# A change to a kernel

A Trainium2 kernel in raw Bass. Each change is traced through the code before it is run; then its result is given, and at the end why.

## The inputs

From the reference program:

~~~python
kernel_name = 'mk_xattn_ffn_d1_seqx_r4_db1f3e'
~~~

The reference program's inputs, by name, type and shape:

~~~text
x: float32 [32, 112, 512]
ctx_2048: float32 [32, 375, 512]
L0_xattn_q_w: float32 [512, 512]
L0_xattn_q_b: float32 [512]
L0_xattn_k_w: float32 [512, 512]
L0_xattn_k_b: float32 [512]
L0_xattn_v_w: float32 [512, 512]
L0_xattn_v_b: float32 [512]
L0_xattn_k_img_w: float32 [512, 512]
L0_xattn_k_img_b: float32 [512]
L0_xattn_v_img_w: float32 [512, 512]
L0_xattn_v_img_b: float32 [512]
L0_xattn_o_w: float32 [512, 512]
L0_xattn_o_b: float32 [512]
L0_xattn_norm_q_w: float32 [512]
L0_xattn_norm_k_w: float32 [512]
L0_xattn_norm_k_img_w: float32 [512]
L0_ffn_w_router: float32 [512]
L0_ffn_wq: float32 [512, 2048]
L0_ffn_bq: float32 [2048]
L0_ffn_wk: float32 [512, 1024]
L0_ffn_bk: float32 [1024]
L0_ffn_wv: float32 [512, 1024]
L0_ffn_bv: float32 [1024]
L0_ffn_wo: float32 [2048, 512]
L0_ffn_w_gate: float32 [512, 2048]
L0_ffn_w_up: float32 [512, 2048]
L0_ffn_w_down: float32 [2048, 512]
L0_ffn_ln1_w: float32 [512]
L0_ffn_ln2_w: float32 [512]
~~~

## The kernel

This version passes the check below. Parts that the changes do not touch are left out, as marked.

~~~python
from contextlib import ExitStack
import concourse.bass as bass
from concourse import mybir
ACT = mybir.ActivationFunctionType
ALU = mybir.AluOpType
AX = mybir.AxisListType
F32 = mybir.dt.float32
F32R = mybir.dt.float32r
BF16 = mybir.dt.bfloat16
B, L, D = 32, 112, 512
IMG, CTX = 257, 375
TXT = CTX - IMG
NH, HD = 16, 32
P = 128
KC = D // P
# ... lines 16 to 21 left out
CTXC = TXT + IMG_MAIN
TOK_ROWS = (L, TXT, P, P)
KEY_AT = (None, 0, TAIL + 1, TAIL + 1 + P)
LN_EPS, RMS_EPS = 1e-5, 1e-6
SCALE = HD ** -0.5
CTX_PARTS = (slice(0, TXT), slice(TXT, CTXC))
CHUNKS = [(0, CHUNK_C), (CHUNK_C, P), (CHUNK_C + P, P)]
TOPK = max(1, int(L * 0.125))
S = B * TOPK
NC = S // L
BPC = B // NC
FH, FKV, FD = 16, 8, 128
FF = 2048
FC = FF // P
FSCALE = FD ** -0.5
HALF = FD // 2
# ... lines 38 to 40 left out
def build(nc, t, out):
    with ExitStack() as ctx:
        def sb(name, shape, dt=F32):
            return ctx.enter_context(nc.sbuf_tensor(name, shape, dt))
        def sem(name):
            return ctx.enter_context(nc.semaphore(name))
        ps = ctx.enter_context(nc.psum_tensor("ps", [P, 8, 512], F32))
        bank0, bank1 = ps[:, 0, :], ps[:, 1, :]
        vtail_dram = nc.dram_tensor("vtail_dram", (B, D), F32, kind="Internal").ap()
        xh_dram = nc.dram_tensor("xh_dram", (B * L, 2 * D), F32, kind="Internal").ap()
        score_dram = nc.dram_tensor("score_dram", (B, L), F32, kind="Internal").ap()
        ident = sb("ident", [P, P])
        ln_eps = sb("ln_eps", [P, 1])
        rms_eps = sb("rms_eps", [P, 1])
        neg_half = sb("neg_half", [P, 1])
        wr = sb("wr", [L, D])
        rank = sb("rank", [L, B])
        later = sb("later", [L, L], BF16)
        slot_far = sb("slot_far", [L, TOPK])
        token_no = sb("token_no", [L, 1])
        token_base = sb("token_base", [L, NC])
        phase1 = ExitStack()
        def p1(name, shape, dt=F32):
            return phase1.enter_context(nc.sbuf_tensor(name, shape, dt))
        W = ["k", "q", "k_img", "v_img", "v", "o"]
        w_hi, w_lo = {}, {}
        for w in W:
            w_hi[w] = p1(f"w_{w}_hi", [P, KC, D], F32R)
            w_lo[w] = p1(f"w_{w}_lo", [P, KC, D], F32R)
# ... lines 70 to 73 left out
        q_bias, k_bias, ki_bias = (p1(n, [P, D]) for n in ("q_bias", "k_bias", "ki_bias"))
        w_txt = p1("w_txt", [P, D])
        w_img = p1("w_img", [P, D])
        out_bias = p1("out_bias", [L, D])
# ... lines 78 to 83 left out
        x_in = p1("x_in", [L, D])
# ... lines 85 to 92 left out
        proj = p1("proj", [P, 4, D + 1])
        nq_row = proj[:, 3, 0:D]
        sq_junk = p1("sq_junk", [P, D + 1], BF16)
# ... lines 96 to 101 left out
        v_txt = p1("v_txt", [CHUNK_C, D])
        v_last = p1("v_last", [CHUNK_C, D])
        v_a = p1("v_a", [P, D])
        v_b = p1("v_b", [P, D])
# ... lines 106 to 115 left out
        stage = prob_flat[:, 0:4 * D].rearrange("p (a n) -> p a n", a=2)
        vbias_cols = prob_flat[:, 4 * D:4 * D + KC * L].rearrange("p (c l) -> p c l", c=KC)
        ctx_tail = prob_flat[:, 4 * D + KC * L:4 * D + KC * (L + B)].rearrange("p (c b) -> p c b", c=KC)
# ... lines 119 to 121 left out
        o_space = p1("o_space", [P, D])
# ... lines 123 to 126 left out
        xh = p1("xh", [L, 2, D])
# ... lines 128 to 132 left out
        out_sb = p1("out_sb", [L, D])
# ... lines 134 to 139 left out
        ring_lo = [sb(f"ring_lo{j}", [P, 4 * FF], F32R) for j in range(3)]
        def parts(rings):
            whole = [r[:].rearrange("p (c n) -> p c n", c=KC) for r in rings]
            half = [rings[1][:, 2 * FF * e:2 * FF * (e + 1)].rearrange("p (c n) -> p c n", c=KC) for e in range(2)]
            return whole[0], half[0], half[1], whole[0], whole[1], rings[2][:].rearrange("p (c n) -> p c n", c=FC)
# ... lines 145 to 148 left out
        fvec = sb("fvec", [P, FH + FKV + 2 * KC])
        bv_row = sb("bv_row", [L, FKV * FD])
        tok = sb("tok", [L, NC], mybir.dt.int32)
        xh_sel = sb("xh_sel", [L, NC, 2, D])
        sel_score = sb("sel_score", [L, NC])
        gate_e = sb("gate_e", [L, NC])
        gate = sb("gate", [L, NC])
        keep = xh_sel[:, :, 0, :]
        sums = sb("sums", [L, NC])
        rstd = sb("rstd", [L, NC])
        under_hT = ExitStack()
        over_hT = under_hT.enter_context(nc.sbuf_tensor("over_hT", [P, KC, S], F32))
        under_hT.close()
        hT_hi = sb("hT_hi", [P, KC, S], F32R)
        over_normed = ExitStack()
        hT_lo = over_normed.enter_context(nc.sbuf_tensor("hT_lo", [P, KC, S], F32R))
        over_normed.close()
        normed = sb("normed", [L, NC, D])
        cos = sb("cos", [P, S])
        sin = sb("sin", [P, S])
        topk = ExitStack()
        def tk(name, shape, dt=F32):
            return topk.enter_context(nc.sbuf_tensor(name, shape, dt))
        chosen = tk("chosen", [L, B], BF16)
        before = tk("before", [L, B])
# ... lines 174 to 178 left out
        qT = qk.enter_context(nc.sbuf_tensor("qT", [P, FH, S], F32))
        kT = qk.enter_context(nc.sbuf_tensor("kT", [P, FKV, S], F32))
        qk.close()
        attnT = qT
        mlp = ExitStack()
        m_prod = mlp.enter_context(nc.sbuf_tensor("m_prod", [P, 2, S], F32))
        m_hi = mlp.enter_context(nc.sbuf_tensor("m_hi", [P, 2, S], F32R))
        m_lo = mlp.enter_context(nc.sbuf_tensor("m_lo", [P, 2, S], F32R))
        down_hi = mlp.enter_context(nc.sbuf_tensor("down_hi", [P, 3, D], F32R))
        mlp.enter_context(nc.sbuf_tensor("mlp_gap", [P, FH * S - 6 * S - 3 * D], F32))
        gate_up_hi = mlp.enter_context(nc.sbuf_tensor("gate_up_hi", [P, 3, 2, KC, P], F32R))
        mlp.close()
        sb("qk_space", [P, (FH + FKV) * S])
        over_vals = ExitStack()
        head_hi = over_vals.enter_context(nc.sbuf_tensor("head_hi", [P, 4, KC, FD], F32R))
        over_vals.close()
# ... lines 195 to 209 stand in the diff
        piece_hi, piece_lo = sem("piece_hi"), sem("piece_lo")
        vecs_ready = sem("vecs_ready")
        pro_full, pro_done, vtail_stored = sem("pro_full"), sem("pro_done"), sem("vtail_stored")
        ctx_loaded, ctx_hi_done, ctx_lo_done = sem("ctx_loaded"), sem("ctx_hi_done"), sem("ctx_lo_done")
        x_loaded, ln1_step, ln1_fixed = sem("x_loaded"), sem("ln1_step"), sem("ln1_fixed")
        xn_ready, xT_hi_done = sem("xn_ready"), sem("xT_hi_done")
        b0_full, b0_done, b1_full, b1_done = sem("b0_full"), sem("b0_done"), sem("b1_full"), sem("b1_done")
        xT_full, xT_lo_done = sem("xT_full"), sem("xT_lo_done")
        sq_done, rms_inv, q_scaled = sem("sq_done"), sem("rms_inv"), sem("q_scaled")
        scaled, turned, k_hi_done, kq_done = sem("scaled"), sem("turned"), sem("k_hi_done"), sem("kq_done")
        tail_step, tail_scaled, tail_turned = sem("tail_step"), sem("tail_scaled"), sem("tail_turned")
        tail_hi_done, tail_ready = sem("tail_hi_done"), sem("tail_ready")
# ... lines 222 to 226 left out
        st_full, exp_done = sem("st_full"), sem("exp_done")
        pv_full, norm_step, pv_done = sem("pv_full"), sem("norm_step"), sem("pv_done")
        oT_hi_done, oT_lo_done, xres_loaded, xres_ready = sem("oT_hi_done"), sem("oT_lo_done"), sem("xres_loaded"), sem("xres_ready")
        ln2_step, ln2_fixed, h_ready = sem("ln2_step"), sem("ln2_fixed"), sem("h_ready")
        rows_ready, passed = sem("rows_ready"), sem("passed")
        score_ready, out_ready = sem("score_ready"), sem("out_ready")
        xh_stored, out_stored, score_stored = sem("xh_stored"), sem("out_stored"), sem("score_stored")
        topk_loaded, score_row_loaded, fvec_loaded = sem("topk_loaded"), sem("score_row_loaded"), sem("fvec_loaded")
        rope_loaded = sem("rope_loaded")
        ring_loaded = [sem(f"ring_loaded{j}") for j in range(3)]
        rank_step, rank_done, chosen_ready, before_full, hot_ready = sem("rank_step"), sem("rank_done"), sem("chosen_ready"), sem("before_full"), sem("hot_ready")
        tok_full, tok_ready, rope_full, rope_ready = sem("tok_full"), sem("tok_ready"), sem("rope_full"), sem("rope_ready")
# ... lines 239 to 245 stand in the diff
        attn_full, attn_ready = sem("attn_full"), sem("attn_ready")
        mid_full, mid_ready = sem("mid_full"), sem("mid_ready")
        mlp_full, silu_exp, silu_step, hid_ready = sem("mlp_full"), sem("silu_exp"), sem("silu_step"), sem("hid_ready")
        down_full, sum_ready, final_ready, scattered = sem("down_full"), sem("sum_ready"), sem("final_ready"), sem("scattered")
        gate_step, gate_exp, consts2 = sem("gate_step"), sem("gate_exp"), sem("consts2")
        hT_hi_done, w_hi_done, w_lo_done = sem("hT_hi_done"), sem("w_hi_done"), sem("w_lo_done")
        gate_up_hi_done, gate_up_lo_done = sem("gate_up_hi_done"), sem("gate_up_lo_done")
        down_hi_done, down_lo_done, down_step = sem("down_hi_done"), sem("down_lo_done"), sem("down_step")
        m_hi_done, m_lo_done = sem("m_hi_done"), sem("m_lo_done")
        block = ctx.enter_context(nc.Block())
        def slot1(n, k):
# ... lines 257 to 270 left out
        def head_weights(h):
            if h < FH + FKV:
                w, lo, cols = (wq, wq_lo, slice(h * FD, (h + 1) * FD)) if h < FH else (wk, wk_lo, slice((h - FH) * FD, (h - FH + 1) * FD))
                return w[:, :, cols], lo[:, :, cols], head_hi[:, h % 4]
            cols = slice(512 * (h - FH - FKV), 512 * (h - FH - FKV + 1))
            return wv[:, :, cols], wv_lo[:, :, cols], wv_hi[:, :, cols]
        @block.sync
        def _(sp):
# ... lines 279 to 298 left out
            def pre():
# ... lines 300 to 303 left out
                def load_rows(names, loaded):
                    for dst, name in names:
                        sp.dma_start(dst, t[name].partition_broadcast(dst.shape[0])).then_inc(loaded, 16)
# ... lines 307 to 320 left out
                load_rows(((out_bias[:], "o_b"), (wr[:], "w_router")), out_rows_loaded)
                for dst, name in ((slot_far, "slot_far"), (token_no, "token_no"), (token_base, "token_base")):
                    sp.dma_start(dst[:], t[name]).then_inc(topk_loaded, 16)
# ... lines 324 to 353 left out
            for dst, name in ((cos_tab, "cos_tab"), (sin_tab, "sin_tab")):
                sp.dma_start(dst[:], t[name]).then_inc(rope_loaded, 16)
            sp.dma_start(fvec[:], t["fvec"]).then_inc(fvec_loaded, 16)
            sp.dma_start(bv_row[:], t["bv"].partition_broadcast(L)).then_inc(fvec_loaded, 16)
# ... lines 358 to 366 left out
        def _(pool):
            def split_ctx(n):
                for part, cols in enumerate(CTX_PARTS):
                    pool.wait_ge(ctx_hi_done, 2 * n + part + 1)
                    nc.gpsimd.tensor_tensor(ctx_lo[:, :, cols], ctx_raw[:, :, cols], ctx_hi[:, :, cols].bitcast(F32), ALU.subtract).then_inc(ctx_lo_done, 1)
            def normalise_x(m):
                pool.wait_ge(ln1_step, 2 * m + 2)
                nc.gpsimd.tensor_tensor(ln1_var[:], ln1_mv[:, 1:2], ln_eps[0:L], ALU.add).then_inc(ln1_fixed, 1)
# ... lines 375 to 378 left out
                nc.gpsimd.tensor_scalar(ln1_shift[:], ln1_mv[:, 0:1], ln1_rstd[:], -1.0, ALU.mult, ALU.mult).then_inc(ln1_fixed, 1)
                pool.wait_ge(ln1_fixed, 3 * m + 3)
                pool.sem_inc(passed, 1)
                nc.gpsimd.tensor_scalar(xn[:], x_in[:], ln1_rstd[:], ln1_shift[:], ALU.mult, ALU.add).then_inc(xn_ready, 1)
            def normalise_h(p):
                pool.wait_ge(ln2_step, 2 * p + 2)
                nc.gpsimd.tensor_tensor(ln2_var[:], ln2_mv[:, 1:2], ln_eps[0:L], ALU.add).then_inc(ln2_fixed, 1)
# ... lines 386 to 389 left out
                nc.gpsimd.tensor_scalar(ln2_shift[:], ln2_mv[:, 0:1], ln2_rstd[:], -1.0, ALU.mult, ALU.mult).then_inc(ln2_fixed, 1)
                pool.wait_ge(ln2_fixed, 3 * p + 3)
                pool.sem_inc(passed, 1)
                nc.gpsimd.tensor_scalar(xh[:, 1], xh[:, 0], ln2_rstd[:], ln2_shift[:], ALU.mult, ALU.add).then_inc(h_ready, 1)
# ... lines 394 to 396 left out
            def output(p):
                pool.wait_ge(score_ready, p + 1)
                nc.gpsimd.tensor_tensor(out_sb[:], xh[:, 0], xh[:, 1], ALU.add).then_inc(out_ready, 1)
            def residual(i):
                pool.wait_ge(xres_loaded, 16 * i + 16)
                nc.gpsimd.tensor_tensor(xh[:, 0], xh[:, 0], out_bias[:], ALU.add).then_inc(xres_ready, 1)
            def pre():
# ... lines 404 to 415 left out
                nc.gpsimd.memset(proj[:, :, D:D + 1], (RMS_EPS * D) ** 0.5)
# ... lines 417 to 433 left out
                nc.gpsimd.tensor_tensor(rstd1[0:B, 4:5], sq_sum[0:B, 4:5], rms_eps[0:B], ALU.add).then_inc(tail_step, 1)
# ... lines 435 to 456 left out
                    inverse_rms(n, 3)
            over_batches(pool, pre, body)
            normalise_h(B - 1)
            output(B - 1)
            def weights_lo(h):
                pool.wait_ge(w_hi_done, h + 1)
                w, lo, hi = head_weights(h)
                nc.gpsimd.tensor_tensor(lo, w, hi.bitcast(F32), ALU.subtract).then_inc(w_lo_done, 1)
            for h in range(4):
                weights_lo(h)
            pool.wait_ge(tok_ready, 1)
# ... lines 468 to 474 stand in the diff
            nc.gpsimd.affine_select(out=causal[:], in_=causal[:], compare_op=ALU.is_ge, fill=MASKED, base=0,
# ... lines 476 to 483 stand in the diff
                    cols = slice(j * P, (j + 1) * P)
                    last = nc.gpsimd.tensor_tensor(lo[:, :, cols], w[:, :, cols], gate_up_hi[:, j % 3, e].bitcast(F32), ALU.subtract)
                last.then_inc(gate_up_lo_done, 1)
            gate_up_rest(0)
            gate_up_rest(1)
            for j in range(FC):
                if j + 2 < FC:
                    gate_up_rest(j + 2)
                pool.wait_ge(down_hi_done, j + 1)
                nc.gpsimd.tensor_tensor(w_down_lo[:, j, :], w_down[:, j, :], down_hi[:, j % 3].bitcast(F32), ALU.subtract).then_inc(down_lo_done, 1)
            for c in range(NC):
                pool.wait_ge(final_ready, c + 1)
                nc.gpsimd.indirect_dma_start(out.rearrange("b l d -> (b l) d"), bass.IndirectOffsetOnAxis(ap=tok[:, c:c + 1], axis=0),
                                             keep[:, c], None).then_inc(scattered, 16)
            pool.wait_ge(scattered, 16 * NC)
        @block.scalar
        def _(act):
            def split_ctx(n, part):
                cols = CTX_PARTS[part]
                if part == 0:
                    act.wait_ge(ctx_loaded, 16 * n + 16)
                nc.scalar.activation(ctx_hi[:, :, cols], ctx_raw[:, :, cols], ACT.Copy).then_inc(ctx_hi_done, 1)
            def x_hi(n):
                act.wait_ge(xT_full, n + 1)
                nc.scalar.activation(xT_hi[:], ps[:, 6, 0:KC * L].rearrange("p (c l) -> p c l", c=KC), ACT.Copy).then_inc(xT_hi_done, 1)
            def squares(n, k):
# ... lines 510 to 514 left out
                nc.scalar.activation(sq_junk[0:rows], proj[0:rows, k, :], ACT.Square, scale=D ** -0.5,
                                     accum_out=sq_sum[0:rows, k:k + 1]).then_inc(sq_done, 1)
            def scale_q(n):
                act.wait_ge(rms_inv, 4 * n + 1)
                nc.scalar.activation(proj[0:L, 0, 0:D], proj[0:L, 0, 0:D], ACT.Copy, scale=rstd1[0:L, 0:1]).then_inc(q_scaled, 1)
            def split_kq(n):
                act.wait_ge(turned, 4 * n + 1)
                q_turned = ps[:, 2, 0:NG * L].rearrange("p (g l) -> p g l", g=NG)
                nc.scalar.activation(q_hi[:], q_turned, ACT.Copy)
                nc.scalar.activation(q_all[:], q_turned, ACT.Copy)
                for k in range(1, 4):
                    rows = TOK_ROWS[k]
                    cols = slice(KEY_AT[k], KEY_AT[k] + rows)
                    k_turned = ps[:, 2 + k, 0:KC * rows].rearrange("p (c l) -> p c l", c=KC)
                    act.wait_ge(turned, 4 * n + k + 1)
                    nc.scalar.activation(k_hi[:, :, cols], k_turned, ACT.Copy)
                    last = nc.scalar.activation(k_all[:, :, cols], k_turned, ACT.Copy)
                last.then_inc(kq_done, 1)
            def turn_top(i, e):
                act.wait_ge(top_full, 2 * i + e + 1)
                nc.scalar.activation(topT[e][:], ps[:, 7, e * L:(e + 1) * L], ACT.Copy).then_inc(topT_ready, 1)
            def exps(i, g):
# ... lines 537 to 539 left out
                nc.scalar.activation(prob[0:CHUNK_C, g % 2, 0, :].rearrange("p (j q) -> p j q", j=GH),
                                     ps[0:CHUNK_C, 2:6, 0:L], ACT.Exp).then_inc(exp_done, 1)
                nc.scalar.activation(prob[:, g % 2, 1:3, :].rearrange("p c (j q) -> p j c q", j=GH),
                                     ps[:, 2:6, L:3 * L].rearrange("p j (c q) -> p j c q", c=2), ACT.Exp).then_inc(exp_done, 1)
            def value_image(n, k):
                full, done, slot, bank, dst = ((b0_full, b0_done, 4 * n + 2, bank0, v_a), (b1_full, b1_done, slot1(n, 2), bank1, v_b))[k]
# ... lines 546 to 548 left out
                nc.scalar.activation(dst[:], bank, ACT.Copy).then_inc(done, 1)
            def value_text(i):
                act.wait_ge(b0_full, 4 * i + 4)
                nc.scalar.activation(v_txt[0:TXT], bank0[0:TXT], ACT.Copy).then_inc(b0_done, 1)
            def o_hi(i):
                act.wait_ge(pv_done, 4 * i + 4)
                nc.scalar.activation(oT_hi[:], oT, ACT.Copy).then_inc(oT_hi_done, 1)
            def pre():
# ... lines 557 to 559 left out
                def piece(j):
                    act.wait_ge(piece_loaded[j % 2], 16 * (j // 2) + 16)
                    nc.scalar.activation(w_hi[W[j // 2]][:, 2 * (j % 2):2 * (j % 2) + 2, :],
                                         stage[:, j % 2, :].rearrange("p (c o) -> p c o", c=2), ACT.Copy).then_inc(piece_hi, 1)
# ... lines 564 to 569 left out
                nc.scalar.activation(k_tail_hi[:], ctx_tail, ACT.Copy).then_inc(tail_split, 1)
# ... lines 571 to 581 left out
                nc.scalar.activation(sq_junk[0:B, 0:D], tail_proj, ACT.Square, scale=D ** -0.5, accum_out=sq_sum[0:B, 4:5]).then_inc(tail_step, 1)
# ... lines 583 to 585 left out
                nc.scalar.activation(xT_hi[:], vbias_cols, ACT.Copy).then_inc(bias_split, 1)
# ... lines 587 to 589 left out
                nc.scalar.activation(k_tail_hi[:], ps[:, 7, 0:KC * B].rearrange("p (c b) -> p c b", c=KC), ACT.Copy).then_inc(tail_hi_done, 1)
# ... lines 591 to 622 left out
            def token_roots(k):
                act.wait_ge(sums_ready, k + 1)
                nc.scalar.activation(rstd[:], sums[:], ACT.Sqrt, bias=rms_eps[0:L], scale=1.0 / D).then_inc(root_ready, 1)
            def hT_scaled(k, at):
                act.wait_ge(fvec_loaded, 32)
                for kc in range(KC):
                    act.wait_ge(hT_full, KC * k + kc + 1)
                    nc.scalar.activation(hT_hi[:, kc, :], ps[:, 4 + kc, 0:S], ACT.Copy, scale=fvec[:, at + kc:at + kc + 1]).then_inc(hT_hi_done, 1)
            def weights_hi(h):
                act.wait_ge(ring_loaded[0 if h < FH else 1], 16 if h < FH else 32)
                if 4 <= h < FH + FKV:
                    act.wait_ge(head_full, h - 3)
                if h >= FH + FKV:
                    act.wait_ge(head_full, FH)
                w, _, hi = head_weights(h)
# ... lines 638 to 657 stand in the diff
                h = k // NC
                if c == 0 and h >= 2:
                    act.wait_ge(attn_full, h - 1)
                nc.scalar.activation(probT[h % 2][:, 0:c + 1, c * L:(c + 1) * L],
                                     ps[0:L, 4 + k % 2, 0:(c + 1) * L].rearrange("t (b q) -> t b q", b=c + 1), ACT.Copy).then_inc(pT_ready, 1)
            for k in range(FH * NC + LAG):
                if k < FH * NC:
                    c = k % NC
                    n_keys = (c + 1) * L
                    act.wait_ge(top_ready, k + 1)
                    if k > LAG:
                        act.wait_ge(pT_full, k - LAG)
                    nc.scalar.activation(prob2[:, k % (LAG + 1), 0:n_keys], ps[0:L, c, 0:n_keys], ACT.Exp, bias=neg_top[:, c:c + 1],
                                         accum_out=prob_sum[:, c:c + 1]).then_inc(prob_ready, 1)
                if k >= LAG:
                    turn_evac(k - LAG)
            def gate_up_rounded(j):
                if j >= 3:
                    act.wait_ge(mlp_full, j - 2)
                for e, w in enumerate((w_gate, w_up)):
                    last = nc.scalar.activation(gate_up_hi[:, j % 3, e], w[:, :, j * P:(j + 1) * P], ACT.Copy)
                last.then_inc(gate_up_hi_done, 1)
            def hidden_rounded(j):
                act.wait_ge(hid_ready, j + 1)
# ... lines 682 to 687 stand in the diff
            gate_up_rounded(0)
            gate_up_rounded(1)
            token_roots(1)
            hT_scaled(1, FH + FKV + KC)
            for j in range(FC):
                if j + 2 < FC:
                    gate_up_rounded(j + 2)
                act.wait_ge(mlp_full, j + 1)
                if j >= 2:
                    act.wait_ge(hid_ready, j - 1)
                nc.scalar.activation(silu_e[:, j % 2, :], ps[:, 2 * (j % 2), 0:S], ACT.Exp, scale=-1.0).then_inc(silu_exp, 1)
                if j:
# ... lines 700 to 704 left out
                nc.scalar.activation(down_hi[:, j % 3], w_down[:, j, :], ACT.Copy).then_inc(down_hi_done, 1)
            hidden_rounded(FC - 1)
        @block.vector
        def _(dve):
# ... lines 709 to 718 left out
            def add_bias(n, k):
                rows, bias = TOK_ROWS[k], (q_bias, k_bias, ki_bias, ki_bias)[k]
                full, done, bank, slot = proj_slot(n, k)
                dve.wait_ge(full, slot + 1)
                nc.vector.tensor_tensor(proj[0:rows, k, 0:D], bank[0:rows], bias[0:rows], ALU.add).then_inc(done, 1)
            def scale_k(n, k):
                rows = TOK_ROWS[k]
                dve.wait_ge(rms_inv, 4 * n + k + 1)
                nc.vector.scalar_tensor_tensor(proj[0:rows, k, 0:D], proj[0:rows, k, 0:D], rstd1[0:rows, k:k + 1],
                                               (w_txt if k == 1 else w_img)[0:rows], ALU.mult, ALU.mult).then_inc(scaled, 1)
# ... lines 729 to 739 left out
            def normalise(i, g):
                dve.wait_ge(pv_full, 4 * i + g + 1)
                bank = ps[:, 6 + g % 2, 0:4 * L].rearrange("p (k q) -> p k q", k=4)
                nc.vector.reciprocal(rec[:], bank[:, 2:4]).then_inc(norm_step, 1)
                dve.wait_ge(norm_step, 8 * i + 2 * g + 1)
                nc.vector.tensor_tensor(o_two[:], bank[:, 0:2], rec[:], ALU.mult).then_inc(norm_step, 1)
# ... lines 746 to 748 left out
                nc.vector.tensor_tensor(oT[:, g], o_two[:, 0], o_two[:, 1], ALU.add).then_inc(pv_done, 1)
# ... lines 750 to 752 left out
            def add_residual(p):
                dve.wait_ge(b1_full, o_slot(p) + 1)
                dve.wait_ge(xres_ready, p + 1)
                nc.vector.tensor_tensor(xh[:, 0], bank1[0:L], xh[:, 0], ALU.add).then_inc(b1_done, 1)
# ... lines 757 to 762 left out
            def ranks(q):
                dve.wait_ge(score_row_loaded, 16 * q + 16)
                nc.vector.scalar_tensor_tensor(equal, score_row[:], score_now[:], later[:], ALU.is_equal, ALU.mult).then_inc(rank_step, 1)
                dve.wait_ge(rank_step, q + 1)
                nc.vector.scalar_tensor_tensor(equal, score_row[:], score_now[:], equal, ALU.is_ge, ALU.subtract,
                                               accum_out=rank[:, bass.ds(q, 1)]).then_inc(rank_done, 1)
            def score(p):
                dve.wait_ge(h_ready, p + 1)
                dve.wait_ge(out_stored, 16 * p + 16)
                nc.vector.scalar_tensor_tensor(score_junk[:], xh[:, 1], 1.0, wr[:], ALU.mult, ALU.mult,
                                               accum_out=score_now[:]).then_inc(score_ready, 1)
            def pre():
# ... lines 775 to 799 left out
                nc.vector.scalar_tensor_tensor(w_txt[:], nq_row, SCALE, w_txt[:], ALU.mult, ALU.mult)
                nc.vector.scalar_tensor_tensor(w_img[:], nq_row, SCALE, w_img[:], ALU.mult, ALU.mult).then_inc(rows_ready, 1)
# ... lines 802 to 807 left out
                nc.vector.tensor_tensor(tail_proj, ps[0:B, 7, :], ki_bias[0:B], ALU.add).then_inc(pro_done, 1)
# ... lines 809 to 814 left out
                nc.vector.scalar_tensor_tensor(tail_proj, tail_proj, sq_sum[0:B, 4:5], w_img[0:B], ALU.mult, ALU.mult).then_inc(tail_scaled, 1)
# ... lines 816 to 818 left out
                nc.vector.tensor_tensor(vbias_cols, vecs[:, 0, :].unsqueeze(2).to_broadcast([P, KC, L]),
                                        vecs[:, 1, :].unsqueeze(2).to_broadcast([P, KC, L]), ALU.add).then_inc(vecs_ready, 1)
# ... lines 821 to 828 left out
                nc.vector.tensor_tensor(out_bias[:], ps[0:L, 7, :], out_bias[:], ALU.add).then_inc(rows_ready, 1)
# ... lines 830 to 877 left out
            nc.vector.scalar_tensor_tensor(before[:], chosen[:], -FAR, ps[0:L, 0, 0:B], ALU.mult, ALU.add).then_inc(rank_step, 1)
# ... lines 879 to 882 left out
            nc.vector.tensor_tensor(tok[:], ps[0:L, 1, 0:NC], token_base[:], ALU.add).then_inc(tok_ready, 1)
            def normalise_tokens(k, src):
                dve.wait_ge(root_ready, k + 1)
                nc.vector.reciprocal(rstd[:], rstd[:]).then_inc(rstd_ready, 1)
                dve.wait_ge(rstd_ready, k + 1)
                for c in range(NC):
                    nc.vector.tensor_scalar(normed[:, c], src(c), rstd[:, c:c + 1], None, ALU.mult).then_inc(normed_ready, 1)
            for c in range(NC):
                dve.wait_ge(gathered[c], 16)
                last = nc.vector.scalar_tensor_tensor(normed[:, c], xh_sel[:, c, 1], 1.0, xh_sel[:, c, 1], ALU.mult, ALU.mult,
                                                      accum_out=sums[:, c:c + 1])
            last.then_inc(sums_ready, 1)
            dve.wait_ge(sums_ready, 1)
            normalise_tokens(0, lambda c: xh_sel[:, c, 1])
            def hT_rest(k, at):
                dve.wait_ge(hT_full, KC * k + KC)
                dve.wait_ge(fvec_loaded, 32)
                for kc in range(KC):
                    dve.wait_ge(hT_hi_done, KC * k + kc + 1)
# ... lines 902 to 942 stand in the diff
                nc.vector.reciprocal(prob_sum[:, c:c + 1], prob_sum[:, c:c + 1]).then_inc(inv_ready, 1)
                dve.wait_ge(inv_ready, k + 1)
                part = prob2[:, k % (LAG + 1), 0:(c + 1) * L]
                nc.vector.tensor_scalar(part, part, prob_sum[:, c:c + 1], None, ALU.mult).then_inc(prob_scaled, 1)
            for k in range(FH * NC + LAG + 3):
                c = k % NC
                if k < FH * NC:
                    dve.wait_ge(att_full, k + 1)
                    nc.vector.tensor_reduce(neg_top[:, c:c + 1], ps[0:L, c, 0:(c + 1) * L], AX.X, ALU.max, negate=True).then_inc(top_ready, 1)
                if 1 <= k <= FH * NC:
                    scale_probs(k - 1)
                h = (k - LAG - 2) // NC - 1
# ... lines 955 to 960 stand in the diff
            for c in range(NC):
                dve.wait_ge(mid_ready, c + 1)
                last = nc.vector.scalar_tensor_tensor(normed[:, c], x_mid[:, c], 1.0, x_mid[:, c], ALU.mult, ALU.mult,
                                                      accum_out=sums[:, c:c + 1])
            last.then_inc(sums_ready, 1)
            dve.wait_ge(sums_ready, 2)
            normalise_tokens(1, lambda c: x_mid[:, c])
            hT_rest(1, FH + FKV + KC)
            def hidden_rest(j):
                dve.wait_ge(m_hi_done, j + 1)
                if j >= 2:
                    dve.wait_ge(down_step, j - 1)
                nc.vector.tensor_tensor(m_lo[:, j % 2, :], m_prod[:, j % 2, :], m_hi[:, j % 2, :].bitcast(F32), ALU.subtract).then_inc(m_lo_done, 1)
            for j in range(FC):
                e = silu_e[:, j % 2, :]
                g, u = (ps[:, 2 * (j % 2) + a, 0:S] for a in range(2))
                dve.wait_ge(silu_exp, j + 1)
                nc.vector.tensor_scalar(e, e, 1.0, None, ALU.add).then_inc(silu_step, 1)
                dve.wait_ge(silu_step, 3 * j + 1)
                nc.vector.reciprocal(e, e).then_inc(silu_step, 1)
                dve.wait_ge(silu_step, 3 * j + 2)
                nc.vector.tensor_tensor(silu_g[:, j % 2, :], g, e, ALU.mult).then_inc(silu_step, 1)
                dve.wait_ge(silu_step, 3 * j + 3)
                nc.vector.tensor_tensor(m_prod[:, j % 2, :], u, silu_g[:, j % 2, :], ALU.mult).then_inc(hid_ready, 1)
# ... lines 985 to 987 left out
            dve.wait_ge(gate_step, NC + 4)
            for c in range(NC):
                dve.wait_ge(down_full, c + 1)
                nc.vector.tensor_tensor(x_mid[:, c], ps[0:L, 4 + c, :], x_mid[:, c], ALU.add).then_inc(sum_ready, 1)
                dve.wait_ge(sum_ready, c + 1)
                nc.vector.scalar_tensor_tensor(keep[:, c], x_mid[:, c], gate[:, c:c + 1], keep[:, c], ALU.mult, ALU.add).then_inc(final_ready, 1)
        @block.tensor
        def _(pe):
            def mm3(o_, a_hi, a_lo, b_hi, b_lo, start, stop):
                nc.tensor.matmul(o_, a_hi, b_hi, start=start, stop=False)
                nc.tensor.matmul(o_, a_hi, b_lo, start=False, stop=False)
                return nc.tensor.matmul(o_, a_lo, b_hi, start=False, stop=stop)
            def project(o_, a_hi, a_lo, cols, w, chunks=range(KC)):
                for kc in chunks:
                    last = mm3(o_, a_hi[:, kc, cols], a_lo[:, kc, cols], w_hi[w][:, kc, :], w_lo[w][:, kc, :], kc == 0, kc == KC - 1)
# ... lines 1003 to 1016 left out
            def keys(n, k):
                cols, w, rows = ((slice(0, TXT), "k", TXT), (slice(TXT, TXT + P), "k_img", P), (slice(TXT + P, CTXC), "k_img", P))[k]
# ... lines 1019 to 1022 left out
                project(bank[0:rows], ctx_hi, ctx_lo, cols, w).then_inc(full, 1)
# ... lines 1024 to 1032 left out
            def values(n, k):
                cols, w, rows = ((slice(TXT, TXT + P), "v_img", P), (slice(TXT + P, CTXC), "v_img", P), (slice(0, TXT), "v", TXT))[k]
                full, done, slot, bank = ((b0_full, b0_done, 4 * n + 2, bank0), (b1_full, b1_done, slot1(n, 2), bank1), (b0_full, b0_done, 4 * n + 3, bank0))[k]
                pe.wait_ge(done, slot)
                project(bank[0:rows], ctx_hi, ctx_lo, cols, w).then_inc(full, 1)
# ... lines 1038 to 1041 left out
            def scores(i, g):
# ... lines 1043 to 1047 left out
                for j in range(GH):
                    head = slice(HD * j, HD * (j + 1))
                    last = nc.tensor.matmul(ps[0:L, 2 + j, 0:NKEY], q_hi[head, g, :], k_hi[head, g, :], start=True, stop=True)
# ... lines 1051 to 1056 left out
            def scores_T(i, g):
# ... lines 1058 to 1063 left out
                for c, (at, rows) in enumerate(CHUNKS):
                    cols = slice(at, at + rows)
                    out_cols = slice(c * L, (c + 1) * L)
                    pick = pick_c if c == 0 else pick_img
                    for j in range(GH):
                        head = slice(HD * j, HD * (j + 1))
                        nc.tensor.matmul(ps[0:rows, 2 + j, out_cols], k_all[head, g, cols], q_all[head, g, :], start=True, stop=False)
                    for j in range(GH):
                        head = slice(HD * j, HD * (j + 1))
                        last = nc.tensor.matmul(ps[0:rows, 2 + j, out_cols], pick[head, g, :], topT[g // 2][head, :], start=False, stop=True)
                last.then_inc(st_full, 1)
            def weighted_values(i, g, n):
# ... lines 1076 to 1087 left out
                for slot, terms in enumerate(sources):
                    for e, (left, c, rows) in enumerate(terms):
                        for j in range(GH):
                            h = GH * g + j
                            cols = slice(HD * h, HD * (h + 1)) if slot < 2 else slice(0, HD)
                            last = nc.tensor.matmul(ps[HD * j:HD * (j + 1), bank, slot * L:(slot + 1) * L], left[0:rows, cols],
# ... lines 1094 to 1174 left out
            last.then_inc(tok_full, 1)
            pe.wait_ge(rope_loaded, 32)
            for k, table in enumerate((cos_tab, sin_tab)):
                nc.tensor.matmul(ps[:, 2 + k, 0:S], table[:], hot, start=True, stop=True).then_inc(rope_full, 1)
            def turn_tokens(k):
                pe.wait_ge(normed_ready, NC * k + NC)
                for kc in range(KC):
                    for c in range(NC):
                        last = nc.tensor.transpose(ps[:, 4 + kc, c * L:(c + 1) * L], normed[:, c, kc * P:(kc + 1) * P], ident[0:L, 0:L])
                    last.then_inc(hT_full, 1)
            turn_tokens(0)
            pe.wait_ge(hT_ready, KC)
# ... lines 1187 to 1193 stand in the diff
                last.then_inc(head_full, 1)
            for k in range(2 * NC):
                half, c = k // NC, k % NC
                pe.wait_ge(w_lo_done, FH + FKV + half + 1)
                if k >= 2:
                    pe.wait_ge(val_ready, k - 1)
# ... lines 1200 to 1206 stand in the diff
                if c == 0:
                    pe.wait_ge(head_ready, FH + h // 2 + 1)
                if k >= NC:
                    pe.wait_ge(prob_ready, k - NC + 1)
                o_ = ps[0:L, c, 0:(c + 1) * L]
                nc.tensor.matmul(o_, qT[:, h, c * L:(c + 1) * L], kT[:, h // 2, 0:(c + 1) * L], start=True, stop=False)
                nc.tensor.matmul(o_[:, c * L:(c + 1) * L], ident_bf[:], causal[:], start=False, stop=True).then_inc(att_full, 1)
            def turn_probs(k):
                c = k % NC
                pe.wait_ge(prob_scaled, k + 1)
                if k >= 2:
                    pe.wait_ge(pT_ready, k - 1)
                for b in range(c + 1):
                    last = nc.tensor.transpose(ps[0:L, 4 + k % 2, b * L:(b + 1) * L], prob2[:, k % (LAG + 1), b * L:(b + 1) * L], ident[0:L, 0:L])
# ... lines 1221 to 1226 stand in the diff
                    last = nc.tensor.matmul(ps[:, 6 + h % 2, b * L:S], vals[:, b, (h // 2) * FD:(h // 2 + 1) * FD], probT[h % 2][:, b, b * L:S],
# ... lines 1228 to 1234 stand in the diff
                if LAG <= k < FH * NC + LAG:
                    turn_probs(k - LAG)
                if k > NC + LAG and (k - LAG) % NC == 1:
                    weigh((k - LAG) // NC - 1)
            pe.wait_ge(ring_loaded[2], 16)
            pe.wait_ge(attn_ready, FH)
            for c in range(NC):
                for h in range(FH):
                    last = nc.tensor.matmul(ps[0:L, c, :], attnT[:, h, c * L:(c + 1) * L], wo[:, h, :], start=h == 0, stop=h == FH - 1)
                last.then_inc(mid_full, 1)
            turn_tokens(1)
            pe.wait_ge(hT_ready, 2 * KC)
            pe.wait_ge(mid_ready, NC)
            def down(j):
                pe.wait_ge(m_lo_done, j + 1)
                pe.wait_ge(down_lo_done, j + 1)
                for c in range(NC):
                    cols = slice(c * L, (c + 1) * L)
                    last = mm3(ps[0:L, 4 + c, :], m_hi[:, j % 2, cols], m_lo[:, j % 2, cols], down_hi[:, j % 3], w_down_lo[:, j, :],
# ... lines 1254 to 1258 left out
            for j in range(FC + 2):
                if j < FC:
# ... lines 1261 to 1263 left out
                    for e, lo in enumerate((w_gate_lo, w_up_lo)):
                        for kc in range(KC):
                            last = mm3(ps[:, 2 * (j % 2) + e, 0:S], gate_up_hi[:, j % 3, e, kc, :], lo[:, kc, j * P:(j + 1) * P],
                                       hT_hi[:, kc, :], hT_lo[:, kc, :], kc == 0, kc == KC - 1)
# ... lines 1268 to 1270 left out
def kernel(**inputs):
# ... lines 1272 to 1292 left out
    arrays["fvec"] = c(np.concatenate([a[f_ + "bq"].reshape(FH, FD).T, a[f_ + "bk"].reshape(FKV, FD).T,
# ... lines 1294 to 1304 left out
    arrays["cos_tab"] = np.concatenate([np.cos(angle), np.cos(angle)], 1).astype(f)
    arrays["sin_tab"] = np.concatenate([np.sin(angle), -np.sin(angle)], 1).astype(f)
# ... lines 1307 to 1312 left out
    out = nc.dram_tensor("out_dram", (B, L, D), F32, kind="ExternalOutput").ap()
# ... lines 1314 to 1316 left out
~~~

## The check

Each version is built for the chip and then run in the instruction-level simulator with its race detector on. The run must end, and the outputs must be finite and agree with the reference within bounds. A version can fail by a data race, a semaphore race, a deadlock, NaN or inf, wrong values, a read of memory that it has not written, or a refusal by the build. The simulator fills memory that was never written with NaN and refuses most reads of bytes that still belong to an earlier tile.

## Change 1, to the kernel above

~~~diff
--- before.py
+++ after.py
@@ -195,15 +195,15 @@
         vals = sb("vals", [L, NC, FKV * FD])
         x_mid = vals[:, :, 0:D]
         rows4 = sb("rows4", [P, LAG + 1, S])
-        biased, rot = rows4[:, 0:2], rows4[:, 2:4]
         causal = sb("causal", [L, L], BF16)
         ident_bf = sb("ident_bf", [L, L], BF16)
         neg_top = sb("neg_top", [L, NC])
         prob_sum = sb("prob_sum", [L, NC])
+        cos_k = sb("cos_k", [P, S])
+        sin_k = sb("sin_k", [P, S])
         prob2 = rows4[0:L]
         probT = [x[0:L].rearrange("l c d -> l (c d)")[:, 0:NC * S].rearrange("l (c s) -> l c s", c=NC) for x in (normed, over_hT)]
-        silu_e = biased
-        silu_g = rot
+        silu_e, silu_g = rows4[:, 0:2], rows4[:, 2:4]
         consts_zeroed, consts_ready = sem("consts_zeroed"), sem("consts_ready")
         vecs_loaded, rows_loaded, tails_loaded = sem("vecs_loaded"), sem("rows_loaded"), sem("tails_loaded")
         piece_loaded = [sem("piece_loaded0"), sem("piece_loaded1")]
@@ -239,7 +239,7 @@
         gathered = [sem(f"gathered{c}") for c in range(NC)]
         sums_ready, root_ready, rstd_ready, normed_ready = sem("sums_ready"), sem("root_ready"), sem("rstd_ready"), sem("normed_ready")
         hT_full, hT_ready = sem("hT_full"), sem("hT_ready")
-        head_full, head_biased, rot_step, head_ready = sem("head_full"), sem("head_biased"), sem("rot_step"), sem("head_ready")
+        head_full, head_read, head_ready = sem("head_full"), sem("head_read"), sem("head_ready")
         val_full, val_ready = sem("val_full"), sem("val_ready")
         att_full, top_ready, prob_ready = sem("att_full"), sem("top_ready"), sem("prob_ready")
         inv_ready, prob_scaled, pT_full, pT_ready = sem("inv_ready"), sem("prob_scaled"), sem("pT_full"), sem("pT_ready")
@@ -468,7 +468,7 @@
             for c in range(NC):
                 nc.gpsimd.indirect_dma_start(xh_sel[:, c].rearrange("l a d -> l (a d)"), None, xh_dram,
                                              bass.IndirectOffsetOnAxis(ap=tok[:, c:c + 1], axis=0)).then_inc(gathered[c], 16)
-            pool.wait_ge(rope_ready, 2)
+            pool.wait_ge(rope_ready, 4)
             nc.gpsimd.memset(causal[:], 0.0)
             nc.gpsimd.memset(ident_bf[:], 0.0).then_inc(consts2, 1)
             pool.wait_ge(consts2, 1)
@@ -476,8 +476,14 @@
                                     pattern=[[-1, L]], channel_multiplier=1)
             nc.gpsimd.affine_select(out=ident_bf[:], in_=ident_bf[:], compare_op=ALU.not_equal, fill=1.0, base=0,
                                     pattern=[[-1, L]], channel_multiplier=1).then_inc(consts2, 1)
-            for h in range(4, FH + FKV + 2):
-                weights_lo(h)
+            def rotate(h):
+                pool.wait_ge(head_read, h + 1)
+                dst = qT[:, h, :] if h < FH else kT[:, h - FH, :]
+                nc.gpsimd.tensor_tensor(dst, dst, rows4[:, h % 4], ALU.add).then_inc(head_ready, 1)
+            for h in range(FH + FKV):
+                if h + 4 < FH + FKV + 2:
+                    weights_lo(h + 4)
+                rotate(h)
             def gate_up_rest(j):
                 pool.wait_ge(gate_up_hi_done, j + 1)
                 for e, (w, lo) in enumerate(((w_gate, w_gate_lo), (w_up, w_up_lo))):
@@ -638,20 +644,16 @@
                 nc.scalar.activation(hi, w, ACT.Copy).then_inc(w_hi_done, 1)
             for h in range(4):
                 weights_hi(h)
+            act.wait_ge(rope_full, 2)
             for k, table in enumerate((cos, sin)):
-                act.wait_ge(rope_full, k + 1)
                 nc.scalar.activation(table[:], ps[:, 2 + k, 0:S], ACT.Copy).then_inc(rope_ready, 1)
+            for k, table in enumerate((cos_k, sin_k)):
+                nc.scalar.activation(table[:], ps[:, 2 + k, 0:S], ACT.Copy, scale=FSCALE).then_inc(rope_ready, 1)
             token_roots(0)
             hT_scaled(0, FH + FKV)
-            for h in range(FH + FKV):
-                act.wait_ge(head_full, h + 1)
-                if h >= 2:
-                    act.wait_ge(head_ready, h - 1)
-                nc.scalar.activation(biased[:, h % 2, :], ps[:, h % 2, 0:S], ACT.Identity, bias=fvec[:, h:h + 1]).then_inc(head_biased, 1)
-                if h + 4 < FH + FKV + 2:
-                    weights_hi(h + 4)
-            act.wait_ge(gate_step, NC)
-            nc.scalar.activation(gate_e[:], sel_score[:], ACT.Exp, scale=-1.0).then_inc(gate_exp, 1)
+            for h in range(4, FH + FKV + 2):
+                weights_hi(h)
+            act.wait_ge(head_ready, FH + FKV)
             def turn_evac(k):
                 c = k % NC
                 act.wait_ge(pT_full, k + 1)
@@ -682,6 +684,8 @@
                 if j >= 2:
                     act.wait_ge(down_step, j - 1)
                 nc.scalar.activation(m_hi[:, j % 2, :], m_prod[:, j % 2, :], ACT.Copy).then_inc(m_hi_done, 1)
+            act.wait_ge(gate_step, NC)
+            nc.scalar.activation(gate_e[:], sel_score[:], ACT.Exp, scale=-1.0).then_inc(gate_exp, 1)
             act.wait_ge(attn_full, FH)
             act.wait_ge(ring_loaded[0], 32)
             act.wait_ge(ring_loaded[1], 48)
@@ -902,41 +906,23 @@
                     nc.vector.scalar_tensor_tensor(hT_lo[:, kc, :], ps[:, 4 + kc, 0:S], fvec[:, at + kc:at + kc + 1],
                                                    hT_hi[:, kc, :].bitcast(F32), ALU.mult, ALU.subtract).then_inc(hT_ready, 1)
             hT_rest(0, FH + FKV)
-            dve.wait_ge(rope_ready, 2)
+            dve.wait_ge(rope_ready, 4)
             for h in range(FH + FKV):
-                dve.wait_ge(head_biased, h + 1)
-                b = biased[:, h % 2, :]
+                dve.wait_ge(head_full, h + 1)
+                if h >= 4:
+                    dve.wait_ge(head_ready, h - 3)
+                head, bias = ps[:, h % 2, 0:S], fvec[:, h:h + 1]
                 dst = qT[:, h, :] if h < FH else kT[:, h - FH, :]
-                if h >= 2:
-                    dve.wait_ge(head_ready, h - 1)
-                r = rot[:, h % 2, :]
-                scale = 1.0 if h < FH else FSCALE
-                nc.vector.scalar_tensor_tensor(r[0:HALF], b[HALF:P], scale, sin[HALF:P], ALU.mult, ALU.mult)
-                nc.vector.scalar_tensor_tensor(r[HALF:P], b[0:HALF], scale, sin[0:HALF], ALU.mult, ALU.mult)
-                nc.vector.scalar_tensor_tensor(dst, b, scale, cos[:], ALU.mult, ALU.mult).then_inc(rot_step, 1)
-                dve.wait_ge(rot_step, h + 1)
-                nc.vector.tensor_tensor(dst, dst, r, ALU.add).then_inc(head_ready, 1)
-            dve.wait_ge(head_ready, FH + FKV)
-            for c in range(NC):
-                if c:
-                    dve.wait_ge(gate_step, c)
-                nc.vector.scalar_tensor_tensor(rows4[0:L].rearrange("l a s -> l (a s)")[:, 0:D], xh_sel[:, c, 1], 1.0, wr[:],
-                                               ALU.mult, ALU.mult, accum_out=sel_score[:, c:c + 1]).then_inc(gate_step, 1)
+                c_, s_ = (cos, sin) if h < FH else (cos_k, sin_k)
+                r = rows4[:, h % 4]
+                nc.vector.scalar_tensor_tensor(r[0:HALF], head[HALF:P], bias[HALF:P], s_[HALF:P], ALU.add, ALU.mult)
+                nc.vector.scalar_tensor_tensor(r[HALF:P], head[0:HALF], bias[0:HALF], s_[0:HALF], ALU.add, ALU.mult)
+                nc.vector.scalar_tensor_tensor(dst, head, bias, c_[:], ALU.add, ALU.mult).then_inc(head_read, 1)
             dve.wait_ge(fvec_loaded, 32)
             for k in range(2 * NC):
                 dve.wait_ge(val_full, k + 1)
                 half = slice(512 * (k // NC), 512 * (k // NC) + 512)
-                nc.vector.tensor_tensor(vals[:, k % NC, half], ps[0:L, 2 + k % 2, :], bv_row[:, half], ALU.add).then_inc(val_ready, 1)
-            dve.wait_ge(gate_exp, 1)
-            nc.vector.tensor_scalar(gate_e[:], gate_e[:], 1.0, None, ALU.add).then_inc(gate_step, 1)
-            dve.wait_ge(gate_step, NC + 1)
-            nc.vector.reciprocal(gate[:], gate_e[:]).then_inc(gate_step, 1)
-            dve.wait_ge(gate_step, NC + 2)
-            nc.vector.tensor_scalar(gate_e[:], gate[:], -1.0, 1.0, ALU.mult, ALU.add).then_inc(gate_step, 1)
-            dve.wait_ge(gate_step, NC + 3)
-            for c in range(NC):
-                last = nc.vector.scalar_tensor_tensor(keep[:, c], xh_sel[:, c, 1], gate_e[:, c:c + 1], xh_sel[:, c, 0], ALU.mult, ALU.add)
-            last.then_inc(gate_step, 1)
+                nc.vector.tensor_tensor(vals[:, k % NC, half], ps[0:L, 6 + k % 2, :], bv_row[:, half], ALU.add).then_inc(val_ready, 1)
             def scale_probs(k):
                 c = k % NC
                 dve.wait_ge(prob_ready, k + 1)
@@ -955,6 +941,21 @@
                 if (k - LAG - 2) % NC == 0 and h >= 0:
                     dve.wait_ge(attn_full, h + 1)
                     nc.vector.tensor_copy(attnT[:, h, :], ps[:, 6 + h % 2, 0:S]).then_inc(attn_ready, 1)
+            for c in range(NC):
+                if c:
+                    dve.wait_ge(gate_step, c)
+                nc.vector.scalar_tensor_tensor(rows4[0:L].rearrange("l a s -> l (a s)")[:, 0:D], xh_sel[:, c, 1], 1.0, wr[:],
+                                               ALU.mult, ALU.mult, accum_out=sel_score[:, c:c + 1]).then_inc(gate_step, 1)
+            dve.wait_ge(gate_exp, 1)
+            nc.vector.tensor_scalar(gate_e[:], gate_e[:], 1.0, None, ALU.add).then_inc(gate_step, 1)
+            dve.wait_ge(gate_step, NC + 1)
+            nc.vector.reciprocal(gate[:], gate_e[:]).then_inc(gate_step, 1)
+            dve.wait_ge(gate_step, NC + 2)
+            nc.vector.tensor_scalar(gate_e[:], gate[:], -1.0, 1.0, ALU.mult, ALU.add).then_inc(gate_step, 1)
+            dve.wait_ge(gate_step, NC + 3)
+            for c in range(NC):
+                last = nc.vector.scalar_tensor_tensor(keep[:, c], xh_sel[:, c, 1], gate_e[:, c:c + 1], xh_sel[:, c, 0], ALU.mult, ALU.add)
+            last.then_inc(gate_step, 1)
             for c in range(NC):
                 dve.wait_ge(mid_full, c + 1)
                 nc.vector.tensor_tensor(x_mid[:, c], ps[0:L, c, :], xh_sel[:, c, 1], ALU.add).then_inc(mid_ready, 1)
@@ -1187,7 +1188,7 @@
             for h in range(FH + FKV):
                 pe.wait_ge(w_lo_done, h + 1)
                 if h >= 2:
-                    pe.wait_ge(head_biased, h - 1)
+                    pe.wait_ge(head_read, h - 1)
                 _, lo, hi = head_weights(h)
                 for kc in range(KC):
                     last = mm3(ps[:, h % 2, 0:S], hi[:, kc, :], lo[:, kc, :], hT_hi[:, kc, :], hT_lo[:, kc, :], kc == 0, kc == KC - 1)
@@ -1200,7 +1201,7 @@
                 _, lo, hi = head_weights(FH + FKV + half)
                 cols = slice(c * L, (c + 1) * L)
                 for kc in range(KC):
-                    last = mm3(ps[0:L, 2 + k % 2, :], hT_hi[:, kc, cols], hT_lo[:, kc, cols], hi[:, kc, :], lo[:, kc, :], kc == 0, kc == KC - 1)
+                    last = mm3(ps[0:L, 6 + k % 2, :], hT_hi[:, kc, cols], hT_lo[:, kc, cols], hi[:, kc, :], lo[:, kc, :], kc == 0, kc == KC - 1)
                 last.then_inc(val_full, 1)
             def att(k):
                 h, c = k // NC, k % NC
@@ -1221,6 +1222,8 @@
                 last.then_inc(pT_full, 1)
             def weigh(h):
                 pe.wait_ge(pT_ready, NC * h + NC)
+                if h == 0:
+                    pe.wait_ge(val_ready, 2 * NC)
                 if h >= 2:
                     pe.wait_ge(attn_ready, h - 1)
                 for b in range(NC):
@@ -1228,7 +1231,6 @@
                                             start=b == 0, stop=b == NC - 1)
                 last.then_inc(attn_full, 1)
             pe.wait_ge(consts2, 2)
-            pe.wait_ge(val_ready, 2 * NC)
             for k in range(FH * NC + LAG + 2):
                 if k < FH * NC:
                     att(k)
~~~

### Trace

1. The hunks in order:
   - Allocation: `biased`/`rot` go; `cos_k`, `sin_k` [P, S] F32 are added; `silu_e`, `silu_g` become `rows4[:, 0:2]` and `rows4[:, 2:4]`.
   - Semaphores: `head_biased` and `rot_step` go, `head_read` comes.
   - Pool: `rope_ready` wait becomes 4; `rotate(h)` is interleaved with `weights_lo(h + 4)`.
   - ACT: waits `rope_full` 2, makes four tables, drops the bias pass, runs `weights_hi(4..25)`, waits `head_ready` 24; `gate_exp` moves after attention.
   - DVE: heads are read directly from PSUM banks 0/1; the gate block moves after attention; values are read from banks 6/7.
   - PE: heads wait on `head_read`, values go to banks 6/7, and the `val_ready` wait moves into `weigh(0)`.

2. Numbers: TOPK = 14, S = 448, NC = 4, FH + FKV = 24. `silu_g` taking rows 2:4 and `rows4[:, h % 4]` need at least four rows, so LAG is at least 3. Its defining line is left out; the four-row `silu` views and the old `rot` fit LAG = 3.

3. Does the space still suffice? The printed permanent tensors, in bytes per partition:
   - ident through token_base: 3000.
   - `ring_lo`: 98304.
   - `fvec` 128, `bv_row` 4096, `tok` 16, `xh_sel` 16384, five small ones 80.
   - `hT_hi` 7168 (under `over_hT`), `normed` 8192 (over `hT_lo`), `cos` and `sin` 3584.
   - `qk_space` 43008, `vals` 16384, `rows4` 7168, the last four 480.

   The sum is 207992; the new pair adds 3584, giving 211576. The Trainium skill gives about 208 KiB usable. About 1,200 remain, and padding of small tensors to 32 bytes would take under 300. Lines 145 to 148 are left out and could hold further space, so this margin is thin but positive on the printed lines.

4. Are the new DVE operands legal? `scalar_tensor_tensor(r[0:HALF], head[HALF:P], bias[HALF:P], s_[HALF:P], ALU.add, ALU.mult)` has one PSUM tensor, one SBUF tensor and an SBUF pointer scalar. Both SBUF inputs start at partition 64, the same quadrant. The second uses 0 and 0. The third has all at 0. One PSUM tensor input is within the skill's limit for VectorE. `rotate` on Pool reads only SBUF.

5. Are the values the same? Before: (head + bias) · scale · table. Now q uses `cos`/`sin` with scale 1, and k uses tables copied with `scale=FSCALE`. The product is equal up to rounding. The sine halves keep their rows: `r[0:HALF]` takes `s_[HALF:P]`. `fvec` was waited for by `dve.wait_ge(fvec_loaded, 32)` inside `hT_rest`.

6. Are the tables written before use? ACT issues four increments of `rope_ready`; DVE waits 4 before head 0. Banks 2/3 are read by ACT before `hT_scaled(0)`, whose increments gate DVE's `hT_ready`, on which PE waits at KC. So `att(2)` and `att(3)` cannot overwrite banks 2/3 early. ACT writes the new bytes only after `rope_full` 2, when PE's reads of both rope tables and `hot` are complete, even if the new tensors lie over them.

7. Head ring of `rows4`. h = 0 writes row 0, h = 3 row 3, without a wait. h = 4 waits `head_ready` 1, which is `rotate(0)`, the reader of row 0. h = 23 waits 20, which is `rotate(19)`, row 3. `head_read` sits on the third DVE op; VectorE's queue is strict FIFO in the skill's account, so the two writes of `r` precede it, and Pool waits for `head_read` h + 1 before its read-modify-write of `dst`.

8. PSUM banks 0/1: PE at head h waits `head_read` h − 1, so head h − 2 has been read. Heads 22 and 23 are the question: nothing in `att` waits on `head_read` 24. `att(0)` comes after the value loop, whose k = 7 waits `val_ready` 6, and DVE issues value adds after its entire head loop. `att` also waits `head_ready` 17. The banks are free.

9. Is there a cycle? Pool at h waits `w_hi_done` h + 5; ACT's `weights_hi(h + 4)` waits `head_full` h + 1; PE's head h needs `w_lo_done` h + 1 (done at Pool's trip h − 4) and `head_read` h − 1; DVE's head h − 2 needs `head_ready` h − 5, and Pool has done h. Trip 0 needs nothing earlier. At h = 19 Pool wants `w_hi_done` 24, hence `head_full` 20, which holds by the same chain. h = 20 and 21 handle weights 24 and 25, whose wait is only `head_full` 16. Trips 22 and 23 only rotate. No cycle appears. ACT's `head_ready` 24 wait follows all of its `weights_hi`.

10. Removed waits. DVE's `head_ready` 24 guarded the junk write to `rows4`; that write has moved. The next writer of `rows4` is ACT's exp into `prob2`, behind `act.wait_ge(head_ready, FH + FKV)`. DVE's `scale_probs(0)` follows `prob_ready`.

11. Value banks 6/7: the earlier readers of them are ACT and DVE for hT, complete at `hT_ready` 4. k = 2 waits `val_ready` 1 before reusing bank 6. `weigh(0)` waits `val_ready` 8, covering both the `vals` data and bank 6; `weigh(1)` follows in order for bank 7. `turn_probs` uses 4/5 and `att` 0 to 3, so neither touches a value bank.

12. Does dropping the early `val_ready` wait expose `hT_lo`, which `probT[0]` overlays through `normed`? ACT's first evacuation waits `pT_full` 1, from a transpose issued after all value matmuls. The skill states that MATMULs complete in program order, so the hT reads are finished. `vals` over `head_hi` is written after `val_full` 1, also behind all heads, and every low part of a head was waited for by PE.

13. Where does `wv_hi` live? Its line is left out. `weights_hi(24)` now follows `head_full` 20 instead of 21 plus `head_ready` 19; its own printed guard is `head_full` 16, which still stands.

14. The gate block. The junk write comes after DVE's last `attn_full` 16 wait, so all `prob2` readers on PE are finished. The count runs 4, then 5, 6, 7, 8 = NC + 4, matching `dve.wait_ge(gate_step, NC + 4)`. ACT waits 4 and gives `gate_exp`; DVE then waits for it. ACT's evacuations are complete by then, so there is no cycle. ACT's later write to `silu_e` is behind `gate_step` 4. `keep[:, c]` overwrites half 0 only, and `mid_ready` reads half 1.

15. Weighing: no race, cycle or wrong operand was found. The riskiest new access is Pool's read-modify-write of `dst` with `rows4[:, h % 4]`, closed by `pool.wait_ge(head_read, h + 1)` and `dve.wait_ge(head_ready, h - 3)`. The remaining doubt is space, about 1.2 KB by the printed sum, plus the hidden lines. The version should pass.

Verdict before the run: it passes the check (chance of passing: 84 in 100).

### Result

The version passed the check. It also gave the right result on a Trainium2 chip.

## Why change 1 passed

A near version failed with a data race:

~~~text
PsumBankConflict: PSUM bank conflict (core 0): DVE READ(ps) and the earlier PE WRITE(ps) both use PSUM bank 2, partitions 0-31, and nothing orders them: the earlier instruction is PE instruction #11908 and engine DVE is only synchronized with PE instructions through #11891.
Prior Instruction I-5690 :  PE Matmult out=[dt.float32@ps_set+1024:[[4096, 112], [1, 336]]] in=[dt.float32@kT_set:[[3584, 128], [1, 336]], dt.float32@qT_set+224:[[7168, 128], [1, 112]]] start_tensor_calc=True stop_tensor_calc=False tile_size=(128, 128) tile_position=(0, 0) 
[cut]
~~~

From that version to this one:

~~~diff
--- before.py
+++ after.py
@@ -923,5 +923,5 @@
                 dve.wait_ge(val_full, k + 1)
                 half = slice(512 * (k // NC), 512 * (k // NC) + 512)
-                nc.vector.tensor_tensor(vals[:, k % NC, half], ps[0:L, 2 + k % 2, :], bv_row[:, half], ALU.add).then_inc(val_ready, 1)
+                nc.vector.tensor_tensor(vals[:, k % NC, half], ps[0:L, 6 + k % 2, :], bv_row[:, half], ALU.add).then_inc(val_ready, 1)
             def scale_probs(k):
                 c = k % NC
@@ -1202,5 +1202,5 @@
                 cols = slice(c * L, (c + 1) * L)
                 for kc in range(KC):
-                    last = mm3(ps[0:L, 2 + k % 2, :], hT_hi[:, kc, cols], hT_lo[:, kc, cols], hi[:, kc, :], lo[:, kc, :], kc == 0, kc == KC - 1)
+                    last = mm3(ps[0:L, 6 + k % 2, :], hT_hi[:, kc, cols], hT_lo[:, kc, cols], hi[:, kc, :], lo[:, kc, :], kc == 0, kc == KC - 1)
                 last.then_inc(val_full, 1)
             def att(k):
~~~

The place most easily broken is PSUM under the value adds. Earlier, `pe.wait_ge(val_ready, 2 * NC)` stood before the attention loop, so no `att` could write a bank that DVE was still reading. The change moves that wait into `weigh(0)`, after the first `att` calls, and `att` writes banks 0 to 3.

The near version kept the values in `ps[0:L, 2 + k % 2, :]`. Its message shows PE writing `ps_set+1024` with `[1, 336]` from `qT_set+224`. That is `att(2)` of head 0: bank 2, 3 · 112 keys. The DVE reader is likely the add at k = 6. Counting matmuls only, from #11891, the 12 of value k = 7 and two each of `att(0)` and `att(1)` lead to #11908.

In this version both lines say `6 + k % 2`. `att` stays in 0 to 3 and `turn_probs` in 4 and 5. The first attention writer of 6 or 7 is `weigh`, and `if h == 0: pe.wait_ge(val_ready, 2 * NC)` puts all eight adds before it.

The rule, that two engines may not use one bank and quadrant unordered, comes from the message; the PSUM skill page says the same and reports a hardware error. The near version on a chip: not run.

The trace in hindsight. The forecast was right. Step 11 decided it: it put `att` in banks 0 to 3 and `turn_probs` in 4 and 5, and closed banks 6 and 7 with `val_ready` 8 in `weigh(0)`. The recount gives 207992 + 3584 = 211576 bytes, about 1,200 under about 212,800, and `head_ready` 17 for `att(0)`. Step 15 named the Pool add into `dst` as the riskiest access; its two waits do close it, but the run of the near version shows the value banks were the tighter place. Steps 2, 3 and 13 rested in part on left-out lines (LAG, further space, the place of `wv_hi`); the pass settles that space sufficed and that the simulator found no race there.

To carry over. When a wait that stood before a loop is moved to a later point inside it, list every PSUM bank that the instructions now ahead of it write, and check that none is still being read under the moved semaphore.
